# A change to a kernel

A Trainium2 kernel in raw Bass. Each change is traced through the code before it is run; then its result is given, and at the end why.

## The inputs

From the reference program:

~~~python
kernel_name = 'mk_sandwich_d1_jaxref_r8_15763e'
_drawn_inputs = setup_inputs
def setup_inputs(seed: int=0):
    np.random.seed(seed)
    _w = jnp.asarray
    def _L0_attn_setup():
        import jax, jax.numpy as jnp
        import numpy as np
        import math
        B, S, D = (4, 256, 128)
        H = 16
        HD = D // H
        DL = 32
        LAMBDA_DECAY = 0.01
        key = jax.random.key(seed)
        ks = jax.random.split(key, 8)
        sc = lambda fan_in: 1.0 / math.sqrt(fan_in)
        return {'x': jax.random.normal(ks[0], (B, S, D), dtype=jnp.float32), 'W_q': jax.random.normal(ks[1], (D, D), dtype=jnp.float32) * sc(D), 'W_k': jax.random.normal(ks[2], (D, D), dtype=jnp.float32) * sc(D), 'W_v': jax.random.normal(ks[3], (D, D), dtype=jnp.float32) * sc(D), 'W_o': jax.random.normal(ks[4], (D, D), dtype=jnp.float32) * sc(D), 'W_down_kv': jax.random.normal(ks[5], (D, DL), dtype=jnp.float32) * sc(D), 'W_up_k': jax.random.normal(ks[6], (DL, D), dtype=jnp.float32) * sc(DL), 'W_up_v': jax.random.normal(ks[7], (DL, D), dtype=jnp.float32) * sc(DL)}
    _L0_attn_in = _L0_attn_setup()
    def _L0_ffn_setup():
        import jax, jax.numpy as jnp
        import numpy as np
        DIM = 128
        HIDDEN = 384
        SCALE = 1.0 / 127.0
        def _dequant(w_int, dtype):
            return w_int.astype(dtype) * jnp.asarray(SCALE, dtype)
        key = jax.random.key(seed)
        k_x, k_g, k_u, k_d = jax.random.split(key, 4)
        x = jax.random.normal(k_x, (4, 256, DIM), dtype=jnp.float32)
        w_gate = jax.random.randint(k_g, (HIDDEN, DIM), -127, 128, dtype=jnp.int32)
        w_up = jax.random.randint(k_u, (HIDDEN, DIM), -127, 128, dtype=jnp.int32)
        w_down = jax.random.randint(k_d, (DIM, HIDDEN), -127, 128, dtype=jnp.int32)
        return {'x': x, 'w_gate': w_gate, 'w_up': w_up, 'w_down': w_down}
    _L0_ffn_in = _L0_ffn_setup()
    _d = {'L0_attn_x': _L0_attn_in['x'], 'L0_attn_W_q': _L0_attn_in['W_q'], 'L0_attn_W_k': _L0_attn_in['W_k'], 'L0_attn_W_v': _L0_attn_in['W_v'], 'L0_attn_W_o': _L0_attn_in['W_o'], 'L0_attn_W_down_kv': _L0_attn_in['W_down_kv'], 'L0_attn_W_up_k': _L0_attn_in['W_up_k'], 'L0_attn_W_up_v': _L0_attn_in['W_up_v'], 'L0_ffn_w_gate': _L0_ffn_in['w_gate'], 'L0_ffn_w_up': _L0_ffn_in['w_up'], 'L0_ffn_w_down': _L0_ffn_in['w_down']}
    _x0 = _d['L0_attn_x']
    _d['L0_attn_x'] = jax.random.normal(jax.random.fold_in(jax.random.key(seed), 1), (8, 512, 128), dtype=_x0.dtype)
    del _x0
    return _d
def setup_inputs(seed=0):
    import zlib
    import numpy as np
    out = dict(_drawn_inputs(seed))
    spreads = {}
    factors = {}
    for name, (base, spread) in spreads.items():
        noise = np.random.default_rng([zlib.crc32(name.encode()), seed]).standard_normal(out[name].shape)
        drawn = base * np.exp(spread * noise) if base else spread * noise
        out[name] = jnp.asarray(drawn.astype(out[name].dtype))
    for name, factor in factors.items():
        out[name] = (out[name] * factor).astype(out[name].dtype)
    return out
~~~

## The kernel

This version passes the check below. Parts that the changes do not touch are left out, as marked.

~~~python
from contextlib import ExitStack
import concourse.bass as bass
from concourse import mybir
F32 = mybir.dt.float32
BF16 = mybir.dt.bfloat16
I32 = mybir.dt.int32
ALU = mybir.AluOpType
ACT = mybir.ActivationFunctionType
B, S, D = 8, 512, 128
H, HD, DL = 16, 8, 32
HID = 384
P = 128
T = S // P
J = HID // P
HG = 4
NG = H // HG
SLOTS = 2 * T * NG
GS = SLOTS // NG
DECAY = 0.01
SCORE_SCALE = 1.0 / float(D) ** 0.5
DEQUANT = 1.0 / 127.0
EPS = 1e-5
Q_PART = (0, 0, 0, 1, 1, 2)
K_PART = (0, 1, 2, 0, 1, 0)
ROWS = HD * len(Q_PART)
MAX_ROW = 2 * ROWS
# ... lines 27 to 37 stand in the diff
    return max(n, 0) if isinstance(n, int) else n
def runs(p):
    if not isinstance(p, int):
        return True, True, True
# ... lines 42 to 53 stand in the diff
    if not (pre if g >= NG else att):
        return g, ()
    return g, range(first, first + MAX_TILES)
def wait(eng, sem, n):
    if isinstance(n, int) and n <= 0:
        return
    eng.wait_ge(sem, n)
def sandwich(nc, x, w_q, w_k, w_v, w_o, w_dkv, w_uk, w_uv, w_gate, w_up, w_down, out):
    with ExitStack() as ctx:
        def sb(name, shape, dt=F32):
            return ctx.enter_context(nc.sbuf_tensor(name, shape, dt))
        def psum(name, shape):
            return ctx.enter_context(nc.psum_tensor(name, shape, F32))
        def sem(name):
            return ctx.enter_context(nc.semaphore(name))
        spill = nc.dram_tensor("qk_parts", (4, 3, P, S), BF16, kind="Internal").ap()
        score = psum("score", [P, 2, 2, S])
        rowscore = psum("rowscore", [P, 2, S])
        o_acc = psum("o_acc", [P, S])
        work = psum("work", [P, S])
        q_op = [sb(f"q_op{i}", [P, H, S], BF16) for i in range(2)]
        ka_op = [sb(f"ka_op{i}", [P, H, S], BF16) for i in range(2)]
        kb_op = [sb(f"kb_op{i}", [P, H, S], BF16) for i in range(2)]
        v_op = [sb(f"v_op{i}", [P, T, H, 32]) for i in range(2)]
        probs = sb("probs", [P, 4, 2, S])
        forms = sb("forms", [P, 4, S])
        parts = sb("parts", [P, 3, 4, S], BF16)
        qk = sb("qk", [P, 2, S])
        x_in = sb("x_in", [P, T, D])
        x_res = sb("x_res", [P, T, D])
        xn = sb("xn", [P, T, D])
        xn_t = sb("xn_t", [P, S])
        o_sb = sb("o_sb", [P, S])
        attn = sb("attn", [P, T, D])
# ... lines 88 to 93 stand in the diff
        row_max = sb("row_max", [P, 2, HG * T])
        max_junk = sb("max_junk", [P, 2, S], BF16)
        neg_max = sb("neg_max", [HG * T, 3, P], BF16)
        max_rest = sb("max_rest", [HG * T, P])
        den = sb("den", [P, T, HG])
# ... lines 99 to 104 stand in the diff
        fix_row = sb("fix_row", [P, S + (T - 1) * P])
        fix_key = sb("fix_key", [P, P])
        wq_sb = sb("wq_sb", [P, D])
        wq_raw = attn[:, 0, :]
        wo_sb = sb("wo_sb", [P, D])
        wkv = sb("wkv", [P, 2, D])
        wd_sb = sb("wd_sb", [P, DL])
# ... lines 112 to 115 left out
        w_int = xn[:, 0:J, :].bitcast(I32), x1n[:, 0:J, :].bitcast(I32), yn[:, 0:J, :].bitcast(I32)
        w_raw = forms[:, 0:3, 0:HID]
        wffn = sb("wffn", [P, 3, J, P])
        x_tiles = x.rearrange("b (t p) d -> b p t d", p=P)
        out_tiles = out.rearrange("b (t p) d -> b p t d", p=P)
        x_loaded, xres_loaded, stored = sem("x_loaded"), sem("xres_loaded"), sem("stored")
        w_loaded, spilled, operands_in, max_in = sem("w_loaded"), sem("spilled"), sem("operands_in"), sem("max_in")
        const_ready, exp_ready, grow_ready = sem("const_ready"), sem("exp_ready"), sem("grow_ready")
        dequantised, sum_ready = sem("dequantised"), sem("sum_ready")
        fold_done, fold_copied = sem("fold_done"), sem("fold_copied")
        turned, turned_copied = sem("turned"), sem("turned_copied")
        op_ones, v_zeroed, v_set = sem("op_ones"), sem("v_zeroed"), sem("v_set")
# ... lines 128 to 137 stand in the diff
        exp_done, pv_done, o_copied = sem("exp_done"), sem("pv_done"), sem("o_copied")
        den_ready = sem("den_ready")
        passed = {e: sem(f"passed_{e}") for e in ("sp", "dve", "pool")}
        def wait_alone(eng, name, awaited, n):
            if isinstance(n, int):
                wait(eng, awaited, n)
            else:
                eng.wait_ge(awaited, n).then_inc(passed[name], 1)
        DMAS_IN = 4 * 3
        block = ctx.enter_context(nc.Block())
        def over_phases(phase):
            def engine(eng):
                phase(eng, -1, 1)
                phase(eng, 0, 0)
                with eng.Fori(0, (B - 2) // 2) as i:
                    phase(eng, i * 2 + 1, 1)
                    phase(eng, i * 2 + 2, 0)
                phase(eng, B - 1, 1)
                phase(eng, B, 0)
# ... lines 157 to 159 left out
        def sync_phase(sp, p, par):
            pre, att, post = runs(p)
            j = p + 1
            nxt = 1 - par
            def maxima_in(gg):
                op, g = (q_op[par] if gg < NG else q_op[nxt]), gg % NG
                wait_alone(sp, "sp", neg3_ready, NG * p + gg + 1)
                for c in range(3):
# ... lines 168 to 177 stand in the diff
                maxima_in(1)
            if pre:
                for half in range(2):
                    wait_alone(sp, "sp", part3_ready, 2 * j + half + 1)
                    for form in (2 * half, 2 * half + 1):
                        sp.dma_start(spill[form].rearrange("c p t -> p c t"), parts[:, :, form, :]).then_inc(spilled, 16)
            if att:
                maxima_in(2)
            if pre:
                wait_alone(sp, "sp", shifted, SLOTS * (j - 1))
                wait_alone(sp, "sp", op_ones, 2)
                wait_alone(sp, "sp", spilled, 64 * (j + 1))
                for form in range(4):
                    op = (q_op, q_op, ka_op, kb_op)[form][nxt]
                    row = ROWS if form in (QB, KB) else 0
                    for n in (3, 2, 1):
                        if form in (KA, KB):
                            src = spill[form, 0:n].rearrange("c (d h) t -> (c d) (h t)", d=HD)
                        else:
                            src = spill[form, 3 - n:4 - n].rearrange("c (d h) t -> c d (h t)", d=HD) \
                                .broadcast_to([n, HD, H * S])
                        sp.dma_start(op[row:row + n * HD].rearrange("p h t -> p (h t)"), src).then_inc(operands_in, 16)
                        row += n * HD
            if att:
                maxima_in(3)
            if pre:
                maxima_in(4)
            if post:
                wait_alone(sp, "sp", out_ready, p)
                sp.dma_start(batch_of(out_tiles, p - 1), x1[:]).then_inc(stored, 16)
        @block.sync
        def _(sp):
            for dst, src in ((wkv[:, 0, :], w_k), (wkv[:, 1, :], w_v), (wd_sb[:], w_dkv), (wup[:, 0, :], w_uk),
                             (wup[:, 1, :], w_uv), (wq_raw, w_q), (wo_sb[:], w_o),
                             (w_int[0], w_gate.rearrange("(j p) d -> p j d", p=P)),
                             (w_int[1], w_up.rearrange("(j p) d -> p j d", p=P)),
# ... lines 214 to 225 stand in the diff
                    pe.wait_ge(operands_in, 16 * DMAS_IN * (p + 1))
                if n % GS == 0:
                    pe.wait_ge(max_in, 16 * 3 * (p * NG + g + 1))
                wait(pe, exp_done, SLOTS * p + n - 1)
                for i in range(2):
                    h = g * HG + 2 * pair + i
                    keys = slice(P * kt, P * kt + P)
                    bank = score[:, n % 2, i, :]
                    if kt < T - 1:
                        pe.matmul(bank[:, P * kt + P:S], ka_op[par][0:ALL_ROWS, h, keys],
                                  q_op[par][0:ALL_ROWS, h, P * kt + P:S], start=True, stop=True, skip_group_check=True)
                    if kt > 0:
                        pe.matmul(bank[:, 0:P * kt], kb_op[par][0:ALL_ROWS, h, keys],
                                  q_op[par][0:ALL_ROWS, h, 0:P * kt], start=True, stop=True, skip_group_check=True)
                    mm = pe.matmul(bank[:, keys], ka_op[par][0:MAX_ROW, h, keys], q_op[par][0:MAX_ROW, h, keys],
                                   start=True, stop=False, skip_group_check=True)
                mm.then_inc(score_ready, 1)
            def shift(n):
                g, kt, pair = n // GS, n % GS // 2, n % 2
                pe.wait_ge(fixed, SLOTS * p + n + 1)
                keys = slice(P * kt, P * kt + P)
                for i in range(2):
                    h = g * HG + 2 * pair + i
                    mm = pe.matmul(score[:, n % 2, i, keys], ka_op[par][MAX_ROW:ALL_ROWS, h, keys],
                                   q_op[par][MAX_ROW:ALL_ROWS, h, keys], start=False, stop=True, skip_group_check=True)
                mm.then_inc(shifted, 1)
            def row_scores(n):
                gg, tiles = max_tiles(p, n)
                side, g = (par if gg < NG else nxt), gg % NG
                for i in tiles:
                    if i == 0 and g == 0:
                        pe.wait_ge(operands_in, 16 * DMAS_IN * (j + 1))
                    wait(pe, rowscore_used, (NG * p + gg) * HG * T + i - 1)
                    h, qt = g * HG + i // T, i % T
                    pe.matmul(rowscore[:, i % 2, :], q_op[side][0:MAX_ROW, h, P * qt:P * qt + P],
                              ka_op[side][0:MAX_ROW, h, :], start=True, stop=True).then_inc(rowscore_ready, 1)
            def weighted(n):
                g, kt = n // GS, n % GS // 2
                pe.wait_ge(exp_done, SLOTS * p + n + 2)
                if kt == 0:
                    wait(pe, o_copied, NG * p + g)
                for i in range(HG):
                    mm = pe.matmul(o_acc[32 * i:32 * i + 32, :], v_op[par][:, kt, g * HG + i, :],
                                   probs[:, (n + i // 2) % 4, i % 2, :], start=kt == 0, stop=kt == T - 1)
                mm.then_inc(pv_done, 1)
            def weighted_last():
                if not post:
                    return
                pe.wait_ge(exp_done, SLOTS * p)
                for i in range(HG):
                    mm = pe.matmul(o_acc[32 * i:32 * i + 32, :], v_op[nxt][:, T - 1, H - HG + i, :],
                                   probs[:, (SLOTS - 2 + i // 2) % 4, i % 2, :], start=False, stop=True)
                mm.then_inc(pv_done, 1)
            def turn(src):
# ... lines 280 to 289 stand in the diff
                    mm = pe.matmul(work[:], w, xn_t[:], start=True, stop=True)
                elif kind == "v":
                    for t in range(T):
                        mm = pe.matmul(work[:, P * t:P * t + P], xn_t[:, P * t:P * t + P], wkv_full[:, 1, :],
                                       start=True, stop=True)
                elif kind == "maxT":
                    pe.wait_ge(rowscore_used, HG * T * (NG * p + i + 1))
                    mm = pe.transpose(work[0:HG * T, 0:P], row_max[:, i % 2, :], ident[:])
                elif kind == "oT":
                    pe.wait_ge(o_copied, NG * (p - 1 if i == 3 else p) + i + 1)
                    mm = turn(lambda t: o_sb[:, P * t:P * t + P])
                elif kind == "aT":
                    mm = turn(lambda t: attn[:, t, :])
                elif kind == "y":
                    for t in range(T):
# ... lines 305 to 332 stand in the diff
            pe.wait_ge(sum_ready, 1)
            pe.transpose(score[:, 0, 0, 0:D], wkv[:, 0, :], ident[:]).then_inc(fold_done, 1)
            pe.wait_ge(fold_copied, 1)
            pe.matmul(score[0:DL, 0, 1, 0:D], wd_sb[:], wkv_sum_t[:], start=True, stop=True).then_inc(fold_done, 1)
            pe.wait_ge(fold_copied, 2)
            for i in range(2):
                mm = pe.matmul(score[:, 0, 0, D * i:D * i + D], lat_t[:], wup[:, i, :], start=True, stop=True)
            mm.then_inc(fold_done, 1)
            for m in range(3):
                pe.wait_ge(dequantised, m + 1)
                for k in range(J):
                    mm = pe.transpose(score[:, 1, m % 2, P * k:P * k + P] if m < 2 else o_acc[:, P * k:P * k + P],
                                      w_raw[:, m, P * k:P * k + P], ident[:])
                mm.then_inc(turned, 1)
            pe.wait_ge(fold_copied, 3)
            pe.wait_ge(turned_copied, 3)
            over_phases(pe_phase)(pe)
# ... lines 350 to 356 stand in the diff
                wait(act, spilled, 64 * j)
                nc.scalar.copy(parts[:, 0, f, :], forms[:, f, :]).then_inc(part1_ready, 1)
            def second_part(half):
                f = slice(2 * half, 2 * half + 2)
                act.wait_ge(rest1_ready, 2 * j + half + 1)
                nc.scalar.copy(parts[:, 1, f, :], forms[:, f, :]).then_inc(part2_ready, 1)
            for n in range(SLOTS):
                if att:
                    act.wait_ge(shifted, SLOTS * p + n + 1)
                    wait(act, pv_done, SLOTS // 2 * p + n // 2 - 1)
                    nc.scalar.activation(probs[:, n % 4], score[:, n % 2], ACT.Exp,
# ... lines 368 to 404 stand in the diff
            nc.scalar.activation(grow[:, 0, :], grow[:, 0, :], ACT.Exp, scale=-DECAY)
            nc.scalar.activation(grow[:, 2, :], grow[:, 2, :], ACT.Exp, scale=-DECAY)
            nc.scalar.activation(grow[:, 1, :], grow[:, 1, :], ACT.Exp, scale=DECAY)
            nc.scalar.activation(fix_row[:], fix_row[:], ACT.Exp, scale=2 * DECAY)
            nc.scalar.activation(fix_key[:], fix_key[:], ACT.Exp, scale=2 * DECAY).then_inc(grow_ready, 1)
            act.wait_ge(fold_done, 1)
            nc.scalar.copy(wkv_sum_t[:], score[:, 0, 0, 0:D]).then_inc(fold_copied, 1)
            act.wait_ge(fold_done, 2)
            nc.scalar.copy(lat_t[:], score[0:DL, 0, 1, 0:D]).then_inc(fold_copied, 1)
            act.wait_ge(w_loaded, 16 * 10)
            nc.scalar.copy(wq_sb[:].rearrange("p (d h) -> p h d", h=H), wq_raw.rearrange("p (h d) -> p h d", h=H))
            act.wait_ge(fold_done, 3)
            nc.scalar.copy(wkv_full[:, 0, :].rearrange("p (d h) -> p h d", h=H),
                           score[:, 0, 0, 0:D].rearrange("p (h d) -> p h d", h=H))
            nc.scalar.copy(wkv_full[:, 1, :], score[:, 0, 0, D:2 * D]).then_inc(fold_copied, 1)
            for m in range(3):
                act.wait_ge(turned, m + 1)
                src = score[:, 1, m, 0:HID] if m < 2 else o_acc[:, 0:HID]
                nc.scalar.copy(wffn[:, m], src.rearrange("p (j q) -> p j q", j=J)).then_inc(turned_copied, 1)
            over_phases(act_phase)(act)
# ... lines 425 to 450 stand in the diff
                block_ = score[:, n % 2, :, P * kt:P * kt + P]
                nc.vector.tensor_tensor(block_, block_, fix_key[:, None, :].broadcast_to([P, 2, P]),
                                        ALU.mult).then_inc(fixed, 1)
            def maxima(n):
                gg, tiles = max_tiles(p, n)
                for i in tiles:
                    wait_alone(dve, "dve", rowscore_ready, (NG * p + gg) * HG * T + i + 1)
                    first = P * (T - 1 - i % T)
                    nc.vector.tensor_tensor_reduce(out=max_junk[:, i % 2, :], in0=rowscore[:, i % 2, :],
                                                   in1=fix_row[:, first:first + S], scale=1.0, scalar=-3.0e38,
                                                   op0=ALU.mult, op1=ALU.max,
                                                   accum_out=row_max[:, gg % 2, i:i + 1]).then_inc(rowscore_used, 1)
            def heads_out(g, done_groups):
                sums = work[:].rearrange("p (t i c) -> p t i c", t=T, i=HG)
                nc.vector.reciprocal(den[:], sums[:, :, :, HD]).then_inc(den_ready, 1)
                dve.wait_ge(den_ready, done_groups + 1)
# ... lines 467 to 520 stand in the diff
            nc.vector.tensor_tensor(wkv[:, 0, :], wkv[:, 0, :], wkv[:, 1, :], ALU.add).then_inc(sum_ready, 1)
            for m in range(3):
                nc.vector.tensor_scalar(w_raw[:, m, :].rearrange("p (j d) -> p j d", j=J), w_int[m], DEQUANT,
                                        0.5 if m == 2 else 1.0, ALU.mult, ALU.mult).then_inc(dequantised, 1)
            dve.wait_ge(const_ready, 3)
            nc.vector.tensor_scalar(fix_row[:], fix_row[:], 0.0, None, ALU.min).then_inc(exp_ready, 1)
            nc.vector.tensor_scalar(fix_key[:], fix_key[:], 0.0, None, ALU.min).then_inc(exp_ready, 1)
            for i in range(2):
                nc.vector.memset(ka_op[i][0:MAX_ROW].rearrange("p h t -> p (h t)").bitcast(F32), 0.0)
                nc.vector.memset(kb_op[i][0:MAX_ROW].rearrange("p h t -> p (h t)").bitcast(F32), 0.0)
                for op in (ka_op, kb_op):
                    ins = nc.vector.memset(op[i][MAX_ROW:ALL_ROWS].rearrange("p h t -> p (h t)").bitcast(I32), TWO_ONES)
                ins.then_inc(op_ones, 1)
            dve.wait_ge(grow_ready, 1)
            over_phases(dve_phase)(dve)
# ... lines 536 to 545 stand in the diff
                                        ALU.mult).then_inc(form_ready, 1)
            def rest(half):
                f = slice(2 * half, 2 * half + 2)
                pool.wait_ge(part1_ready, 2 * j + half + 1)
                nc.gpsimd.tensor_tensor(forms[:, f, :], forms[:, f, :], parts[:, 0, f, :],
                                        ALU.subtract).then_inc(rest1_ready, 1)
            def third_part(half):
                f = slice(2 * half, 2 * half + 2)
                pool.wait_ge(part2_ready, 2 * j + half + 1)
# ... lines 555 to 601 stand in the diff
                                    pattern=[[-1, P]], channel_multiplier=1).then_inc(const_ready, 1)
            nc.gpsimd.iota(fix_row[:], pattern=[[-1, S + (T - 1) * P]], base=(T - 1) * P, channel_multiplier=1,
                           allow_small_or_imprecise_dtypes=True).then_inc(const_ready, 1)
            nc.gpsimd.iota(fix_key[:], pattern=[[1, P]], base=0, channel_multiplier=-1,
                           allow_small_or_imprecise_dtypes=True).then_inc(const_ready, 1)
            nc.gpsimd.iota(grow[:], pattern=[[0, 3], [1, S]], base=-(S // 2), channel_multiplier=0,
                           allow_small_or_imprecise_dtypes=True).then_inc(exp_ready, 1)
            for i in range(2):
                nc.gpsimd.memset(v_op[i][:], 0.0).then_inc(v_zeroed, 1)
                pool.wait_ge(v_zeroed, i + 2)
                nc.gpsimd.memset(v_op[i][:, :, :, HD:HD + 1], 1.0).then_inc(v_set, 1)
# ... lines 613 to 617 left out
def kernel(**inputs):
# ... lines 619 to 623 left out
    for name in INPUTS:
        a = np.ascontiguousarray(inputs[name])
        arrays[name] = a
        args.append(nc.dram_tensor(name, a.shape, mybir.dt.from_np(a.dtype), kind="ExternalInput").ap())
    out = nc.dram_tensor("out", (B, S, D), F32, kind="ExternalOutput").ap()
# ... lines 629 to 631 left out
~~~

## The check

Each version is built for the chip and then run in the instruction-level simulator with its race detector on. The run must end, and the outputs must be finite and agree with the reference within bounds. A version can fail by a data race, a semaphore race, a deadlock, NaN or inf, wrong values, a read of memory that it has not written, or a refusal by the build. The simulator fills memory that was never written with NaN and refuses most reads of bytes that still belong to an earlier tile.

## Change 1, to the kernel above

~~~diff
--- before.py
+++ after.py
@@ -27,11 +27,11 @@
 ALL_ROWS = MAX_ROW + 3
 TWO_ONES = 0x3F803F80
 QA, QB, KA, KB = range(4)
-PRE = {2: ("xT", 0), 3: ("q", 0), 5: ("k", 0), 10: ("v", 0), 28: ("maxT", 4)}
-ATT = {4: ("maxT", 1), 12: ("maxT", 2), 20: ("maxT", 3), 9: ("oT", 0), 19: ("oT", 1), 27: ("oT", 2)}
-POST = {1: ("oT", 3), 6: ("aT", 0), 7: ("y", 0), 13: ("x1T", 0), 14: ("gate", 0), 16: ("up", 0),
-        17: ("gate", 1), 21: ("up", 1), 22: ("gate", 2), 24: ("up", 2), 25: ("down", 0)}
-SLOT = {job: slot for part in (PRE, ATT, POST) for slot, job in part.items()}
+PRE = ((2, "xT", 0), (3, "q", 0), (6, "k", 0), (7, "v", 0), (28, "maxT", 4))
+ATT = ((4, "maxT", 1), (12, "maxT", 2), (20, "maxT", 3), (9, "oT", 0), (18, "oT", 1), (26, "oT", 2))
+POST = ((1, "oT", 3), (4, "aT", 0), (5, "y", 0), (12, "x1T", 0), (13, "gate", 0), (15, "up", 0),
+        (17, "gate", 1), (19, "up", 1), (21, "gate", 2), (23, "up", 2),
+        (25, "down", 0), (27, "down", 1), (28, "down", 2), (29, "down", 3))
 LEAD = 12
 MAX_TILES = 2
 def started(n):
@@ -42,12 +42,14 @@
     return p + 1 < B, 0 <= p < B, p >= 1
 def jobs(p):
     pre, att, post = runs(p)
-    return {**(PRE if pre else {}), **(ATT if att else {}), **(POST if post else {})}
-def job_number(p, slot):
+    return sorted(((PRE if pre else ()) + (ATT if att else ()) + (POST if post else ())), key=lambda job: job[0])
+def jobs_of(p, n):
+    return [(kind, i) for slot, kind, i in jobs(p) if slot == n]
+def job_number(p, kind, i=0):
     def whole(n):
         return min(n, B) if isinstance(n, int) else n
     before = len(PRE) * whole(p + 1) + len(ATT) * started(p) + len(POST) * started(p - 1)
-    return before + sum(s <= slot for s in jobs(p))
+    return before + [(k, m) for _, k, m in jobs(p)].index((kind, i)) + 1
 def max_tiles(p, n):
     g, first = (n + LEAD) // GS, (n + LEAD) % GS * MAX_TILES
     pre, att, _ = runs(p)
@@ -88,6 +90,7 @@
         yn = sb("yn", [P, T, D])
         x1 = sb("x1", [P, T, D])
         x1n, x1n_t = x_res, xn_t
+        gates = sb("gates", [P, S])
         th = sb("th", [P, S])
         attn_t = th
         hid = sb("hid", [P, J, S])
@@ -99,6 +102,7 @@
         stats = [sb(f"stats{i}", [P, T, 6]) for i in range(4)]
         moments = [sb(f"moments{i}", [P, T, 2]) for i in range(4)]
         rstd = [sb(f"rstd{i}", [P, T]) for i in range(4)]
+        mean_off = [sb(f"mean_off{i}", [P, T]) for i in range(4)]
         ident = sb("ident", [P, P])
         minus_half = sb("minus_half", [P, T])
         grow = sb("grow", [P, 3, S])
@@ -128,10 +132,13 @@
         job_done, job_read = sem("job_done"), sem("job_read")
         form_ready, part1_ready, rest1_ready = sem("form_ready"), sem("part1_ready"), sem("rest1_ready")
         part2_ready, part3_ready = sem("part2_ready"), sem("part3_ready")
-        rstd_ready = [sem(f"rstd_ready_{n}") for n in ("x", "y", "x1", "f")]
+        root_ready = [sem(f"root_ready_{n}") for n in ("x", "y", "x1", "f")]
+        scales_ready = [sem(f"scales_ready_{n}") for n in ("x", "y", "x1", "f")]
+        normed = [sem(f"normed_{n}") for n in ("x", "y", "x1", "f")]
+        silu_ready = sem("silu_ready")
         ln_step = [sem(f"ln_step_{n}") for n in ("x", "y", "x1", "f")]
         x1_ready = sem("x1_ready")
-        tanh_ready, out_ready = sem("tanh_ready"), sem("out_ready")
+        out_ready = sem("out_ready")
         rowscore_ready, rowscore_used = sem("rowscore_ready"), sem("rowscore_used")
         neg1_ready, rest_ready, neg2_ready, neg3_ready = sem("neg1_ready"), sem("rest_ready"), sem("neg2_ready"), sem("neg3_ready")
         score_ready, fixed, shifted = sem("score_ready"), sem("fixed"), sem("shifted")
@@ -168,10 +175,10 @@
                     sp.dma_start(op[MAX_ROW + c:MAX_ROW + c + 1, g * HG:(g + 1) * HG, :]
                                  .rearrange("p h (q t) -> p (h q) t", q=T), neg_max[:, c, :]).then_inc(max_in, 16)
             if post:
-                wait_alone(sp, "sp", job_done, job_number(p - 1, SLOT["x1T", 0]) if not isinstance(p, int) or p > 1 else 0)
+                wait_alone(sp, "sp", job_done, job_number(p - 1, "x1T") if not isinstance(p, int) or p > 1 else 0)
                 sp.dma_start(x_res[:], batch_of(x_tiles, p - 1)).then_inc(xres_loaded, 16)
             if pre:
-                wait_alone(sp, "sp", ln_step[0], 4 * j)
+                wait_alone(sp, "sp", normed[0], j)
                 sp.dma_start(x_in[:], batch_of(x_tiles, j)).then_inc(x_loaded, 16)
                 wait_alone(sp, "sp", operands_in, 16 * DMAS_IN * j)
             if att:
@@ -214,12 +221,11 @@
                              (w_int[2], w_down.rearrange("d (j p) -> d j p", p=P))):
                 sp.dma_start(dst, src).then_inc(w_loaded, 16)
             over_phases(sync_phase)(sp)
-            sp.wait_ge(stored, 16 * B)
+            sp.wait_ge(stored, 16 * (B + 1))
             sp.wait_ge(spilled, 16 * 4 * B)
         def pe_phase(pe, p, par):
             pre, att, post = runs(p)
             j, nxt = p + 1, 1 - par
-            todo = jobs(p)
             def scores(n):
                 g, kt, pair = n // GS, n % GS // 2, n % 2
                 if n == 0:
@@ -280,10 +286,10 @@
                 for t in range(T):
                     mm = pe.transpose(work[:, P * t:P * t + P], src(t), ident[:])
                 return mm
-            def job(kind, i, n):
-                wait(pe, job_read, job_number(p, n) - 1)
+            def job(kind, i):
+                wait(pe, job_read, job_number(p, kind, i) - 1)
                 if kind == "xT":
-                    pe.wait_ge(ln_step[0], 4 * (j + 1))
+                    pe.wait_ge(normed[0], j + 1)
                     mm = turn(lambda t: xn[:, t, :])
                 elif kind in "qk":
                     w = wq_sb[:] if kind == "q" else wkv_full[:, 0, :]
@@ -305,28 +311,31 @@
                         mm = pe.matmul(work[:, P * t:P * t + P], attn_t[:, P * t:P * t + P], wo_sb[:],
                                        start=True, stop=True)
                 elif kind == "x1T":
-                    pe.wait_ge(ln_step[2], 4 * p)
+                    pe.wait_ge(normed[2], p)
                     mm = turn(lambda t: x1n[:, t, :])
                 elif kind in ("gate", "up"):
                     mm = pe.matmul(work[:], wffn[:, 0 if kind == "gate" else 1, i, :], x1n_t[:], start=True, stop=True)
                 else:
-                    for t in range(T):
-                        for k in range(J):
-                            mm = pe.matmul(work[:, P * t:P * t + P], hid[:, k, P * t:P * t + P], wffn[:, 2, k, :],
-                                           start=k == 0, stop=k == J - 1)
+                    for k in range(J):
+                        mm = pe.matmul(work[:, 0:P], hid[:, k, P * i:P * i + P], wffn[:, 2, k, :],
+                                       start=k == 0, stop=k == J - 1)
                 mm.then_inc(job_done, 1)
+            if att:
+                scores(0)
+            row_scores(0)
             for n in range(SLOTS):
-                if att:
-                    scores(n)
-                row_scores(n)
+                if att and n + 1 < SLOTS:
+                    scores(n + 1)
                 if att:
                     shift(n)
-                if n in todo:
-                    job(*todo[n], n)
+                for kind, i in jobs_of(p, n):
+                    job(kind, i)
                 if n == 0:
                     weighted_last()
                 elif att and n % 2 == 0:
                     weighted(n - 2)
+                if n + 1 < SLOTS:
+                    row_scores(n + 1)
         @block.tensor
         def _(pe):
             pe.wait_ge(const_ready, 1)
@@ -350,7 +359,12 @@
         def act_phase(act, p, par):
             pre, att, post = runs(p)
             j, nxt = p + 1, 1 - par
-            todo = jobs(p)
+            def norm_apply(src, dst, which, b):
+                act.wait_ge(scales_ready[which], b + 1)
+                for t in range(T):
+                    ins = nc.scalar.activation(dst[:, t, :], src[:, t, :], ACT.Identity,
+                                               scale=rstd[which][:, t:t + 1], bias=mean_off[which][:, t:t + 1])
+                ins.then_inc(normed[which], 1)
             def first_part(half):
                 f = slice(2 * half, 2 * half + 2)
                 act.wait_ge(form_ready, 2 * j + half + 1)
@@ -368,37 +382,54 @@
                                          scale=SCORE_SCALE).then_inc(exp_done, 1)
                 if (post and n == 0) or (att and n and n % GS == 0):
                     act.wait_ge(pv_done, SLOTS // 2 * p + n // 2)
-                    wait(act, job_done, job_number(p, SLOT["oT", n // GS - 2] if n > GS else 1 if n else 0))
+                    wait(act, job_done, job_number(p, "oT", n // GS - 2) if n > GS else job_number(p, "oT", 3) if n and post
+                         else job_number(p - 1, "oT", 2) if post else 0)
                     nc.scalar.copy(o_sb[:], o_acc[:]).then_inc(o_copied, 1)
+                for kind, i in jobs_of(p, n):
+                    if kind in ("maxT", "oT", "up"):
+                        continue
+                    act.wait_ge(job_done, job_number(p, kind, i))
+                    if kind == "xT":
+                        nc.scalar.copy(xn_t[:], work[:]).then_inc(job_read, 1)
+                    elif kind in ("q", "k"):
+                        nc.scalar.copy(qk[:, 0 if kind == "q" else 1, :], work[:]).then_inc(job_read, 1)
+                    elif kind == "v":
+                        wait(act, pv_done, SLOTS // 2 * (j - 1))
+                        act.wait_ge(v_set, 2)
+                        nc.scalar.copy(v_op[nxt][:, :, :, 0:HD],
+                                       work[:].rearrange("p (t h d) -> p t h d", t=T, h=H)).then_inc(job_read, 1)
+                    elif kind == "aT":
+                        nc.scalar.copy(attn_t[:], work[:]).then_inc(job_read, 1)
+                    elif kind == "y":
+                        act.wait_ge(stored, 16 * p)
+                        nc.scalar.copy(yn[:].rearrange("p t d -> p (t d)"), work[:]).then_inc(job_read, 1)
+                    elif kind == "x1T":
+                        nc.scalar.copy(x1n_t[:], work[:]).then_inc(job_read, 1)
+                    elif kind == "gate":
+                        nc.scalar.activation(th[:], work[:], ACT.Tanh, scale=0.5)
+                        nc.scalar.copy(gates[:], work[:]).then_inc(job_read, 1)
+                    elif kind == "down":
+                        if i == 0:
+                            act.wait_ge(x1_ready, p)
+                        nc.scalar.copy(yn[:, i, :], work[:, 0:P]).then_inc(job_read, 1)
                 if pre:
-                    if n == 6:
+                    if n == 1:
+                        norm_apply(x_in, xn, 0, j)
+                    elif n == 6:
                         first_part(0)
+                    elif n == 8:
+                        first_part(1)
                     elif n == 9:
                         second_part(0)
-                    elif n == 8:
-                        first_part(1)
                     elif n == 11:
                         second_part(1)
-                if n not in todo:
-                    continue
-                kind, i = todo[n]
-                if kind in ("xT", "q", "k", "v", "aT", "x1T", "gate"):
-                    act.wait_ge(job_done, job_number(p, n))
-                if kind == "xT":
-                    nc.scalar.copy(xn_t[:], work[:]).then_inc(job_read, 1)
-                elif kind in ("q", "k"):
-                    nc.scalar.copy(qk[:, 0 if kind == "q" else 1, :], work[:]).then_inc(job_read, 1)
-                elif kind == "v":
-                    wait(act, pv_done, SLOTS // 2 * (j - 1))
-                    act.wait_ge(v_set, 2)
-                    nc.scalar.copy(v_op[nxt][:, :, :, 0:HD],
-                                   work[:].rearrange("p (t h d) -> p t h d", t=T, h=H)).then_inc(job_read, 1)
-                elif kind == "aT":
-                    nc.scalar.copy(attn_t[:], work[:]).then_inc(job_read, 1)
-                elif kind == "x1T":
-                    nc.scalar.copy(x1n_t[:], work[:]).then_inc(job_read, 1)
-                elif kind == "gate":
-                    nc.scalar.activation(th[:], work[:], ACT.Tanh, scale=0.5).then_inc(tanh_ready, 1)
+                if post:
+                    if n == 7:
+                        norm_apply(yn, yn, 1, p - 1)
+                    elif n == 10:
+                        norm_apply(x1, x1n, 2, p - 1)
+                    elif n == 31:
+                        norm_apply(yn, yn, 3, p - 1)
         @block.scalar
         def _(act):
             act.wait_ge(exp_ready, 3)
@@ -425,26 +456,17 @@
         def dve_phase(dve, p, par):
             pre, att, post = runs(p)
             j = p + 1
-            todo = jobs(p)
             def norm_statistics(src, which, b):
                 step, st, mo, rs = ln_step[which], stats[which], moments[which], rstd[which]
-                per = 4 if which in (0, 2) else 3
                 for t in range(T):
-                    ins = nc.vector.bn_stats(st[:, t, :], src(t))
+                    ins = nc.vector.bn_stats(st[:, t, :], src[:, t, :])
                 ins.then_inc(step, 1)
-                wait_alone(dve, "dve", step, per * b + 1)
+                wait_alone(dve, "dve", step, 3 * b + 1)
                 for t in range(T):
                     ins = nc.vector.bn_aggr(mo[:, t, :], st[:, t, :])
                 ins.then_inc(step, 1)
-                dve.wait_ge(step, per * b + 2)
+                dve.wait_ge(step, 3 * b + 2)
                 nc.vector.tensor_scalar(rs[:], mo[:, :, 1], EPS, None, ALU.add).then_inc(step, 1)
-            def norm_apply(src, dst, which, b, done):
-                mo, rs = moments[which], rstd[which]
-                dve.wait_ge(rstd_ready[which], b + 1)
-                for t in range(T):
-                    ins = nc.vector.tensor_scalar(dst[:, t, :], src(t), mo[:, t, 0:1], rs[:, t:t + 1],
-                                                  ALU.subtract, ALU.mult)
-                ins.then_inc(done, 1)
             def fix(n):
                 kt = n % GS // 2
                 dve.wait_ge(score_ready, SLOTS * p + n + 1)
@@ -467,54 +489,40 @@
                 dst = attn[:, :, g * HG * HD:(g + 1) * HG * HD].rearrange("p t (i d) -> p t i d", i=HG)
                 nc.vector.tensor_tensor(dst, sums[:, :, :, 0:HD], den[:, :, :, None].broadcast_to([P, T, HG, HD]),
                                         ALU.mult).then_inc(job_read, 1)
-            def tile(buf):
-                return lambda t: buf[:, P * t:P * t + P]
             for n in range(SLOTS):
                 if att:
                     fix(n)
-                if pre and n == 1:
-                    norm_apply(lambda t: x_in[:, t, :], xn, 0, j, ln_step[0])
-                if post and n == 8:
-                    norm_apply(tile(work), yn, 1, p - 1, job_read)
-                if post and n == 11:
-                    norm_apply(lambda t: x1[:, t, :], x1n, 2, p - 1, ln_step[2])
-                if post and n == 26:
-                    norm_apply(tile(work), yn, 3, p - 1, job_read)
                 maxima(n)
                 if pre and n == 0:
                     dve.wait_ge(x_loaded, 16 * (j + 1))
-                    wait(dve, job_done, job_number(p, 0))
-                    norm_statistics(lambda t: x_in[:, t, :], 0, j)
-                if post and n == 10:
+                    norm_statistics(x_in, 0, j)
+                if post and n == 6:
+                    dve.wait_ge(job_read, job_number(p, "y"))
+                    norm_statistics(yn, 1, p - 1)
+                if post and n == 9:
                     dve.wait_ge(x1_ready, p)
-                    norm_statistics(lambda t: x1[:, t, :], 2, p - 1)
-                if todo.get(n - 1, ("", 0))[0] == "gate":
-                    dve.wait_ge(tanh_ready, J * (p - 1) + todo[n - 1][1] + 1)
-                    nc.vector.scalar_tensor_tensor(out=th[:], in0=th[:], scalar=1.0, in1=work[:],
-                                                   op0=ALU.add, op1=ALU.mult).then_inc(job_read, 1)
-                if n not in todo:
-                    continue
-                kind, i = todo[n]
-                number = job_number(p, n)
-                if kind in ("maxT", "oT", "y", "up", "down"):
-                    dve.wait_ge(job_done, number)
-                if kind == "maxT":
-                    mg = NG * p + i
-                    raw = work[0:HG * T, 0:P]
-                    wait(dve, max_in, 48 * mg)
-                    nc.vector.tensor_scalar(neg_max[:, 0, :], raw, -1.0, None, ALU.mult).then_inc(neg1_ready, 1)
-                    dve.wait_ge(neg1_ready, mg + 1)
-                    nc.vector.scalar_tensor_tensor(out=max_rest[:], in0=raw, scalar=-1.0, in1=neg_max[:, 0, :],
-                                                   op0=ALU.mult, op1=ALU.subtract).then_inc(job_read, 1)
-                elif kind == "oT":
-                    heads_out(i, NG * (p - 1 if i == 3 else p) + i)
-                elif kind == "y":
-                    norm_statistics(tile(work), 1, p - 1)
-                elif kind == "up":
-                    dve.wait_ge(job_read, number - 1)
-                    nc.vector.tensor_tensor(hid[:, i, :], th[:], work[:], ALU.mult).then_inc(job_read, 1)
-                elif kind == "down":
-                    norm_statistics(tile(work), 3, p - 1)
+                    norm_statistics(x1, 2, p - 1)
+                if post and n == 30:
+                    dve.wait_ge(job_read, job_number(p, "down", T - 1))
+                    norm_statistics(yn, 3, p - 1)
+                for kind, i in jobs_of(p, n):
+                    number = job_number(p, kind, i)
+                    if kind == "maxT":
+                        mg = NG * p + i
+                        raw = work[0:HG * T, 0:P]
+                        dve.wait_ge(job_done, number)
+                        wait(dve, max_in, 48 * mg)
+                        nc.vector.tensor_scalar(neg_max[:, 0, :], raw, -1.0, None, ALU.mult).then_inc(neg1_ready, 1)
+                        dve.wait_ge(neg1_ready, mg + 1)
+                        nc.vector.scalar_tensor_tensor(out=max_rest[:], in0=raw, scalar=-1.0, in1=neg_max[:, 0, :],
+                                                       op0=ALU.mult, op1=ALU.subtract).then_inc(job_read, 1)
+                    elif kind == "oT":
+                        dve.wait_ge(job_done, number)
+                        heads_out(i, NG * (p - 1 if i == 3 else p) + i)
+                    elif kind == "up":
+                        dve.wait_ge(silu_ready, J * (p - 1) + i + 1)
+                        dve.wait_ge(job_done, number)
+                        nc.vector.tensor_tensor(hid[:, i, :], th[:], work[:], ALU.mult).then_inc(job_read, 1)
         @block.vector
         def _(dve):
             dve.wait_ge(w_loaded, 16 * 10)
@@ -536,10 +544,9 @@
         def pool_phase(pool, p, par):
             pre, att, post = runs(p)
             j = p + 1
-            todo = jobs(p)
             def form(half):
                 f = slice(2 * half, 2 * half + 2)
-                pool.wait_ge(job_read, job_number(p, SLOT["k" if half else "q", 0]))
+                pool.wait_ge(job_read, job_number(p, "k" if half else "q"))
                 wait(pool, part3_ready, 2 * j)
                 nc.gpsimd.tensor_tensor(forms[:, f, :], qk[:, half:half + 1, :].broadcast_to([P, 2, S]),
                                         grow[:, half and 1 or 0:(half and 1 or 0) + 2, :],
@@ -555,47 +562,55 @@
                 nc.gpsimd.tensor_tensor(parts[:, 2, f, :], forms[:, f, :], parts[:, 1, f, :],
                                         ALU.subtract).then_inc(part3_ready, 1)
             def inverse_root(which, b):
-                pool.wait_ge(ln_step[which], (4 if which in (0, 2) else 3) * b + 3)
-                nc.gpsimd.tensor_tensor(rstd[which][:], rstd[which][:], minus_half[:], ALU.pow).then_inc(rstd_ready[which], 1)
+                pool.wait_ge(ln_step[which], 3 * b + 3)
+                nc.gpsimd.tensor_tensor(rstd[which][:], rstd[which][:], minus_half[:], ALU.pow).then_inc(root_ready[which], 1)
+                pool.wait_ge(root_ready[which], b + 1)
+                nc.gpsimd.scalar_tensor_tensor(out=mean_off[which][:], in0=moments[which][:, :, 0], scalar=-1.0,
+                                               in1=rstd[which][:], op0=ALU.mult, op1=ALU.mult).then_inc(scales_ready[which], 1)
             for n in range(SLOTS):
                 if pre and n == 0:
                     inverse_root(0, j)
-                if n in todo and todo[n][0] == "maxT":
-                    mg = NG * p + todo[n][1]
-                    wait_alone(pool, "pool", job_read, job_number(p, n))
-                    nc.gpsimd.tensor_copy(neg_max[:, 1, :], max_rest[:]).then_inc(neg2_ready, 1)
-                    pool.wait_ge(neg2_ready, mg + 1)
-                    nc.gpsimd.tensor_tensor(neg_max[:, 2, :], max_rest[:], neg_max[:, 1, :],
-                                            ALU.subtract).then_inc(neg3_ready, 1)
                 if pre and n == 4:
                     form(0)
-                if pre and n == 6:
+                for kind, i in jobs_of(p, n):
+                    if kind == "maxT":
+                        mg = NG * p + i
+                        wait_alone(pool, "pool", job_read, job_number(p, kind, i))
+                        nc.gpsimd.tensor_copy(neg_max[:, 1, :], max_rest[:]).then_inc(neg2_ready, 1)
+                        pool.wait_ge(neg2_ready, mg + 1)
+                        nc.gpsimd.tensor_tensor(neg_max[:, 2, :], max_rest[:], neg_max[:, 1, :],
+                                                ALU.subtract).then_inc(neg3_ready, 1)
+                    elif kind == "gate":
+                        pool.wait_ge(job_read, job_number(p, kind, i))
+                        nc.gpsimd.scalar_tensor_tensor(out=th[:], in0=th[:], scalar=1.0, in1=gates[:],
+                                                       op0=ALU.add, op1=ALU.mult).then_inc(silu_ready, 1)
+                if pre and n == 7:
                     form(1)
-                if pre and n == 7:
+                if post and n == 6:
+                    inverse_root(1, p - 1)
+                if post and n == 7:
+                    pool.wait_ge(xres_loaded, 16 * p)
+                    pool.wait_ge(normed[1], p)
+                    pool.wait_ge(stored, 16 * p)
+                    nc.gpsimd.tensor_tensor(x1[:], yn[:], x_res[:], ALU.add).then_inc(x1_ready, 1)
+                if pre and n == 8:
                     rest(0)
-                if post and n == 7:
-                    inverse_root(1, p - 1)
-                if post and n == 8:
-                    pool.wait_ge(xres_loaded, 16 * p)
-                    pool.wait_ge(job_read, job_number(p, SLOT["y", 0]))
-                    wait(pool, stored, 16 * (p - 1))
-                    nc.gpsimd.tensor_tensor(x1[:], yn[:], x_res[:], ALU.add).then_inc(x1_ready, 1)
                 if pre and n == 9:
                     rest(1)
-                if post and n == 10:
+                if post and n == 9:
                     inverse_root(2, p - 1)
                 if pre and n == 10:
                     third_part(0)
                 if pre and n == 11:
                     third_part(1)
-                if post and n == 25:
+                if post and n == 30:
                     inverse_root(3, p - 1)
-                if post and n == 26:
-                    pool.wait_ge(job_read, job_number(p, SLOT["down", 0]))
+                if post and n == 31:
+                    pool.wait_ge(normed[3], p)
                     nc.gpsimd.tensor_tensor(x1[:], yn[:], x1[:], ALU.add).then_inc(out_ready, 1)
         @block.gpsimd
         def _(pool):
-            nc.gpsimd.memset(minus_half[:], -0.5)
+            nc.gpsimd.memset(minus_half[:], -0.5).then_inc(stored, 16)
             nc.gpsimd.memset(ident[:], 0.0).then_inc(v_zeroed, 1)
             pool.wait_ge(v_zeroed, 1)
             nc.gpsimd.affine_select(out=ident[:], in_=ident[:], compare_op=ALU.not_equal, fill=1.0, base=0,
~~~

### Trace

1. Hunks in order.
- Job tables become tuples. Slots move, "down" splits into four, and some slots hold two jobs (4, 12, 28). `job_number` goes by list index.
- New SBUF: `gates` (2048 B) and `mean_off` (64 B).
- Semaphores: `rstd_ready` and `tanh_ready` go; `root_ready`, `scales_ready`, `normed`, `silu_ready` come.
- Sync: x_in waits on `normed[0]`; the final `stored` count is 16*(B+1).
- PE: `scores` runs one slot ahead, `row_scores(n+1)` closes the trip, "down" uses `work[:, 0:P]`.
- ACT: applies the norms, copies y, gate and down out of PSUM.
- DVE: statistics of SBUF `x_in`, `yn`, `x1`; "up" waits `silu_ready`.
- Pool: computes `mean_off`, the silu product, new slots; the `minus_half` memset adds 16 to `stored`.

2. Job counts. PRE has 5, ATT 6, POST 14. A full phase orders oT3, xT, q, maxT1, aT, y, k, v, oT0, maxT2, x1T, gate0, up0, gate1, oT1, up1, maxT3, gate2, up2, down0, oT2, down1, maxT4, down2, down3: 25. Each has exactly one `job_read`: DVE for maxT, oT and up, ACT for the rest. `wait(pe, job_read, job_number(p, kind, i) - 1)` serialises `work`, so no two engines meet in its bank.

3. Does `job_number(p - 1, "oT", 2)` hold in the first loop trip, p=1 symbolic? There `started(p-2)` is -1 unclamped, and the list is the full one: 5*1 + 0 - 14 + 21 = 12. The true number is 5 + 10 = 15. So the wait is too weak for ACT's write of `o_sb` against PE's oT2 reads. But the same copy first has `act.wait_ge(pv_done, SLOTS // 2 * p + n // 2)`, 16 at p=1, reached only by `weighted_last` in phase 1, issued after oT2 on PE. The Trainium skill's TensorE page says MATMULs start and complete in program order, so the read is over. At p=2 the number is exact.

4. Sync's `job_number(p - 1, "x1T")` at symbolic p=1: 5 - 14 + 11 = 2. `x_res` then holds only the w_up integers; `job_done` of 2 means PE passed `turned_copied` 3, hence the dequantisation read them. For p=2 it is exact and the x1T transpose has finished.

5. Score banks. `scores(n+1)` writes `score[:, (n+1)%2]`, waiting `exp_done` 32p+n, which is exp(n-1), the last reader of that parity. n=0: 32p, last phase's slot 31. n=30: exp(29). `shift(n)` adds to the other parity after `fixed`; the intervening `start=True` matmuls clear bits only in their own banks. exp(n-1) needs shift(n-1), already issued in trip n-1.

6. Probs and o_acc. exp(4) needs `pv_done` 16p+1, from `weighted(0)` in trip 2; PE first demands exp(4) in trip 5. At n=8 ACT needs 16p+4, from `weighted(6)` in trip 8; slot 8 holds no job. Slots 16 and 24 are empty too. oT0 at 9, oT1 at 18, oT2 at 26 follow copies at 8, 16, 24. No cycle.

7. Row maxima. Group 1 ends at n=3 (first = 15%8*2 = 14), maxT1 at 4; group 2 ends at 11, group 3 at 19, group 4 at 27, with maxT at 12, 20, 28. `row_scores(n+1)` needs DVE `maxima(n)`, whose tiles were issued at the end of trip n-1. `row_scores(20)`, issued in trip 19, waits `operands_in`, fed by pool's third part at 11 and the sync queue after maxT2. `scores(8)` in trip 7 needs maxT1's DMA, produced from slot 4. All earlier than the demand.

8. Two jobs in a slot. Slot 4: DVE reads maxT1, PE turns aT, ACT reads it; ACT's exp(4) follows shift(4), which precedes jobs. DVE's maxima(4) was fed in trip 3. Slots 12 and 28 go the same way.

9. Norm chain for y. ACT writes `yn` at 5; DVE statistics at 6 wait `job_read`; pool root at 6; ACT applies at 7 on `scales_ready[1]`; pool adds x1 at 7 on `normed[1]`. Pool's `form(1)` precedes that add, so ACT's `first_part(1)` at 8 is fed. x1 statistics at 9, pool `rest(1)` then root at 9, ACT apply at 10, x1T at 12. `rest(1)` needs ACT's n=8 only. Final: down3 at 29, statistics and root at 30, apply and add at 31. No engine waits on a later trip of another.

10. Reuse of `rstd`, `moments` and `mean_off` by the next batch: does ACT finish reading first? Kind 0: DVE waits `x_loaded`, issued after `normed[0]` j. Kind 1 and 3: DVE waits an ACT `job_read` that follows the earlier apply. Kind 2: `x1_ready` follows `normed[1]`, later on ACT than the old apply. `ln_step` is now uniformly 3 per batch, and pool waits `root_ready` between its two dependent instructions.

11. `yn` and `x1` reuse. y at phase p waits `stored` 16p, and the store follows `out_ready`, so the final add has read `yn`. down0 waits `x1_ready` p before overwriting `yn`. Pool waits `stored` 16p before rewriting `x1`.

12. The seed on `stored`. p=1 needs 16: the memset. p=2 needs 32: memset plus store 0. The end needs 16*9 = 144 = 16 + 8*16. Could another increment meet a wait? Store p-1 waits `out_ready` p, after pool's own wait of 16p and, by `normed[3]`, after ACT's. So each wait precedes the next increment. The Trainium skill's overview lists compute increments of 1, and its DMA page asks for a dedicated semaphore, 0 at first DMA use; this mixture breaks that advice. Counts stay exact multiples of 16, but acceptance stays a residual doubt.

13. Silu. ACT writes `th`, then `gates` with `job_read`; ACT is FIFO. Pool makes (th+1)*gates, `silu_ready`; DVE's up waits 3(p-1)+i+1. gate1 rewrites both only after up0's `job_read`. The 0.5 is in `w_raw` for m=2. `th` as `attn_t` at slot 4 follows up2 of the last phase by the job chain.

14. Values. (x*rstd) + (-mean*rstd) equals the old (x-mean)*rstd. "down" i gives tokens of tile i on partitions, matching `yn[:, i, :]`. `v_op` at slot 7 still waits `pv_done` 16p, after `weighted_last`.

15. Legality and space. Pool's new operands (`th`, `gates`, `moments`, `rstd`, `mean_off`) are all SBUF; ACT scale and bias are `[P, 1]` pointers, which the skill's ScalarE page allows. Whether pool takes `scalar_tensor_tensor` the Trainium skill does not say. Bytes per partition: operands 98304, v_op 16384, probs 16384, forms 8192, parts 12288, qk 4096, the rest through wffn about 51400 if the omitted weights are full size: about 207050 against about 212800. It fits.

16. Weighing: every ordering examined closes. The riskiest access is the phase-1 overwrite of `o_sb` under a short `job_done` count, closed by the `pv_done` wait. Remaining doubt lies in the seeded DMA semaphore and the pool instruction. The forecast is a pass.

Verdict before the run: it passes the check (chance of passing: 80 in 100).

### Result

The version was refused by the build.

~~~text
ValueError: I-6188: Engine Pool is invalid for TensorScalarPtr instruction. Must be DVE. A scalar_tensor_tensor runs only on the Vector engine (DVE), and the compiler refuses the program. Use nc.vector.scalar_tensor_tensor
  line 630, in _: over_phases(pool_phase)(pool)
  line 157, in engine: phase(eng, -1, 1)
  line 572, in pool_phase: inverse_root(0, j)
  line 568, in inverse_root: nc.gpsimd.scalar_tensor_tensor(out=mean_off[which][:], in0=moments[which][:, :, 0], scalar=-1.0,
~~~

## Trying a fix

The build refuses `nc.gpsimd.scalar_tensor_tensor`: I-6188 says this instruction runs only on DVE. Lines 572 and 568 lead through phase -1 to the `mean_off` call in `inverse_root`, a line that the change added. Step 15 had only doubted whether Pool takes it. The new `gate` branch in `pool_phase` makes the same call on `th` and `gates`; the build stopped before reaching it, since phase -1 has no POST jobs. A repair has to supply -mean * rstd and (th + 1) * gates in legal forms. Pool already uses `tensor_tensor`. DVE can write the negated mean beside its variance, so Pool needs one product. For silu, th * gates + gates is two Pool products and sums, with a completion wait between them and two counts per gate. This keeps both tasks on Pool instead of moving them to DVE.

~~~diff
--- before.py
+++ after.py
@@ -467,4 +467,5 @@
                 ins.then_inc(step, 1)
                 dve.wait_ge(step, 3 * b + 2)
+                nc.vector.tensor_scalar(mean_off[which][:], mo[:, :, 0], -1.0, None, ALU.mult)
                 nc.vector.tensor_scalar(rs[:], mo[:, :, 1], EPS, None, ALU.add).then_inc(step, 1)
             def fix(n):
@@ -521,5 +522,5 @@
                         heads_out(i, NG * (p - 1 if i == 3 else p) + i)
                     elif kind == "up":
-                        dve.wait_ge(silu_ready, J * (p - 1) + i + 1)
+                        dve.wait_ge(silu_ready, 2 * (J * (p - 1) + i + 1))
                         dve.wait_ge(job_done, number)
                         nc.vector.tensor_tensor(hid[:, i, :], th[:], work[:], ALU.mult).then_inc(job_read, 1)
@@ -566,6 +567,6 @@
                 nc.gpsimd.tensor_tensor(rstd[which][:], rstd[which][:], minus_half[:], ALU.pow).then_inc(root_ready[which], 1)
                 pool.wait_ge(root_ready[which], b + 1)
-                nc.gpsimd.scalar_tensor_tensor(out=mean_off[which][:], in0=moments[which][:, :, 0], scalar=-1.0,
-                                               in1=rstd[which][:], op0=ALU.mult, op1=ALU.mult).then_inc(scales_ready[which], 1)
+                nc.gpsimd.tensor_tensor(mean_off[which][:], mean_off[which][:], rstd[which][:],
+                                        ALU.mult).then_inc(scales_ready[which], 1)
             for n in range(SLOTS):
                 if pre and n == 0:
@@ -583,6 +584,7 @@
                     elif kind == "gate":
                         pool.wait_ge(job_read, job_number(p, kind, i))
-                        nc.gpsimd.scalar_tensor_tensor(out=th[:], in0=th[:], scalar=1.0, in1=gates[:],
-                                                       op0=ALU.add, op1=ALU.mult).then_inc(silu_ready, 1)
+                        nc.gpsimd.tensor_tensor(th[:], th[:], gates[:], ALU.mult).then_inc(silu_ready, 1)
+                        pool.wait_ge(silu_ready, 2 * (J * (p - 1) + i) + 1)
+                        nc.gpsimd.tensor_tensor(th[:], th[:], gates[:], ALU.add).then_inc(silu_ready, 1)
                 if pre and n == 7:
                     form(1)
~~~

Both refused calls become `tensor_tensor`, which Pool already issues. `mean_off` is written under the waits that protect `rstd`, before the third `ln_step` count, and Pool's product follows that count. `silu_ready` rises by two per gate, so Pool waits for the odd count and DVE for the even one. No space is added. The seed of 16 on `stored` and the moved slots have not yet run and may hide another fault; a pass is still more likely. Chance of passing: 74 in 100.

The patched version passed the check.

The run confirms that both new forms build and that the doubled `silu_ready` counts hold; the patched version was not run on a chip. The patch cures the fault. It gives up the single Pool instruction for the silu product and the form (th + 1) * gates, whose rounding differs; the mean offset still takes one Pool instruction. "Two Pool products and sums" miscounts: the silu is one Pool product and one Pool sum. "This keeps both tasks on Pool" is false in part: DVE now negates the mean. No other printed place needs mending.

## Why change 1 failed

The rule is the build's own: a `scalar_tensor_tensor` belongs to the Vector engine. It is settled before any wait or value matters, and the operands are not what is objected to. Before the change nothing printed broke the rule: the norm was applied by DVE, and the product of `th` was issued as `nc.vector`.

On a chip. The build refuses this version, so no program exists and nothing reaches a chip.

The trace in hindsight. Step 15 went wrong. It reached the place and left open whether Pool takes `scalar_tensor_tensor`; step 16 then carried that as residual doubt beside a forecast of a pass. Nothing in the trace supported the assumption that Pool would accept the form.

The printed code gave a warning. Before the change, the visible `scalar_tensor_tensor` calls are all `nc.vector`: the one for `max_rest` and the one for `th`. The visible Pool arithmetic uses only `tensor_tensor` and `tensor_copy`. The change moved the `th` form from `nc.vector` to `nc.gpsimd` and added another, so no printed line of the passing kernel vouched for either. That is a warning, not proof.

The other doubt, the memset's 16 on `stored` in step 12, was not a fault for this check: the patched version keeps it and passes. The recounts in steps 3 and 4 (12 against 15, and 2) hold.

To carry over. When a change moves an instruction to another engine, check that this engine accepts that instruction form, not only its operands; here `scalar_tensor_tensor` belongs to the Vector engine alone. A form that the passing code never issues on the new engine should weigh heavily in the forecast.
